# A change to a kernel

A Trainium2 kernel in raw Bass. Each change is traced through the code before it is run; then its result is given, and at the end why.

## The inputs

From the reference program:

~~~python
kernel_name = 'mk_conv_preact_d2_conv_nhwc128_r4_c935c3'
~~~

The reference program's inputs, by name, type and shape:

~~~text
x: float32 [16, 32, 32, 32]
L0_conv_ln_w: float32 [32]
L0_conv_ln_b: float32 [32]
L0_conv_Wq: float32 [32, 128]
L0_conv_Wk: float32 [32, 128]
L0_conv_Wv: float32 [32, 128]
L0_conv_Wg: float32 [32, 128]
L0_conv_bg: float32 [128]
L0_conv_Wo: float32 [128, 32]
L0_conv_bo: float32 [32]
L1_conv_alpha_in: float32 [1]
L1_conv_beta_in: float32 [1]
L1_conv_W_la: float32 [32, 32]
L1_conv_b_la: float32 [32]
L1_conv_W_ga: float32 [32, 32]
L1_conv_b_ga: float32 [32]
L1_conv_W_lb: float32 [32, 32]
L1_conv_b_lb: float32 [32]
L1_conv_W_gb: float32 [32, 32]
L1_conv_b_gb: float32 [32]
L1_conv_alpha_o: float32 [1]
L1_conv_beta_o: float32 [1]
L1_conv_W_go: float32 [32, 32]
L1_conv_b_go: float32 [32]
L1_conv_W_lo: float32 [32, 32]
L1_conv_b_lo: float32 [32]
~~~

## The kernel

This version passes the check below. Parts that the changes do not touch are left out, as marked.

~~~python
import concourse.bass as bass
from concourse import mybir
from contextlib import ExitStack
f32 = mybir.dt.float32
f16 = mybir.dt.float16
bf16 = mybir.dt.bfloat16
ACT = mybir.ActivationFunctionType
ALU = mybir.AluOpType
AX = mybir.AxisListType
N, L, D, H, C = 16, 32, 32, 8, 16
A2, A4 = 4, 8
SB = 4
NS = L // SB
QS = SB * A4
COLS = QS * N
HP = H // 2
EPS = 1e-5
HI, LO = 0, 1
def build(nc, x, ln_w, ln_b, Wq, Wk, Wv, Wg, bg, Wo, bo, al_in, be_in, W_la, b_la, W_ga, b_ga,
          W_lb, b_lb, W_gb, b_gb, al_o, be_o, W_go, b_go, W_lo, b_lo, out):
    ctx = ExitStack()
    with ctx:
        def sb(name, shape, dt=f32):
            return ctx.enter_context(nc.sbuf_tensor(name, shape, dt))
        sem_names = {}
        def sem(name):
            s = ctx.enter_context(nc.semaphore(name))
            sem_names[name] = s
            return s
        x_tok = sb("x_tok", [128, A2, L, D])
        xT = sb("xT", [128, NS * COLS])
        zc = sb("zc", [128, 2, A2, SB, D])
# ... lines 33 to 35 left out
        znT = sb("znT", [128, 2, COLS], f16)
# ... lines 37 to 42 left out
        PT = PP[:, 1]
# ... lines 44 to 49 left out
        ident = sb("ident", [128, 128])
# ... lines 51 to 53 left out
        allsum = sb("allsum", [128, 2, 128])
# ... lines 55 to 57 left out
        wkT = sb("wkT", [128, D])
        wqTm = S_sb[:, 0:16].rearrange("p q a n -> p (q a n)").rearrange("p (h m) -> p h m", h=H)
# ... lines 60 to 74 left out
        gn_mv = sb("gn_mv", [128, 2, D])
# ... lines 76 to 81 stand in the diff
        ln_ve = sb("ln_ve", [128, 2, A2 * SB])
        ln_rs = sb("ln_rs", [128, 2, A2 * SB])
# ... lines 84 to 92 stand in the diff
        b1_r = sb("b1_r", [128, 2, 2, 2, D])
        b1_s = sb("b1_s", [128, 3, 2, 2, D], bf16)
        B1 = sb("B1", [128, 2, A2, 2, D], bf16)
        ones_bf = sb("ones_bf", [128, 128], bf16)
        ones_col = sb("ones_col", [128, 1])
        col = sb("col", [128, 16])
        g2 = sb("g2", [128, 12, N])
        ksum = sb("ksum", [128, 2, 8])
        ksum2 = sb("ksum2", [128, 2])
        (Bgo, Blo, Ain, Bin, Aout, Bout, V, RV, SC, KR, KS, KT, CV, T0, BGH, RW) = range(16)
        z1 = [t_sb[:, k].rearrange("p q h i -> p (q h i)").rearrange("p (a n b) -> p a n b", a=A4, n=N)
              for k in (HI, LO)]
        z1f = [v.rearrange("p (f n b) -> p f n b", f=A4, n=4)
               for v in (zc[:, :, :, :, :].rearrange("p k a b d -> p (k a b d)"), sq[:, :])]
# ... lines 107 to 120 left out
        tg = tg[:, 0:4096]
# ... lines 122 to 128 stand in the diff
        PS = [ctx.enter_context(nc.psum_tensor(f"PS{i}", [128, 512], f32)) for i in range(8)]
# ... lines 130 to 133 left out
        bank_w = PS[7]
        x_in = [sem(f"x_in{i}") for i in range(A2)]
        wts_in = sem("wts_in")
        wts2_in = sem("wts2_in")
        zeros_w = sem("zeros_w")
        zeros_z = sem("zeros_z")
        sq_ok = sem("sq_ok")
# ... lines 141 to 150 stand in the diff
        ln_0 = sem("ln_0")
# ... lines 152 to 156 left out
        zbd_ld = sem("zbd_ld")
        zT_mm = sem("zT_mm")
        zT_ok = sem("zT_ok")
# ... lines 160 to 164 left out
        s_mm = sem("s_mm")
# ... lines 166 to 182 left out
        x1_st = sem("x1_st")
# ... lines 184 to 192 stand in the diff
        bbd_ld = [sem("bbd_ld0"), sem("bbd_ld1")]
        k_mm = sem("k_mm")
        k_cp = sem("k_cp")
        k_sq = sem("k_sq")
        k_st = sem("k_st")
        kT_ld = [sem(f"kT_ld{g}") for g in range(4)]
        go_mm = sem("go_mm")
        go_th = sem("go_th")
        k_ok = sem("k_ok")
        ks_mm = sem("ks_mm")
        lo_mm = sem("lo_mm")
        lo_s = sem("lo_s")
        lo_g = sem("lo_g")
        x2_ok = [sem("x2_ok0"), sem("x2_ok1")]
        x2_mm = sem("x2_mm")
        x2_cp = [sem("x2_cp0"), sem("x2_cp1")]
# ... lines 209 to 215 stand in the diff
            v = ap.unsqueeze(axis)
            return v.to_broadcast([n if i == axis else s for i, s in enumerate(v.shape)])
        def wait_zn(engine, j):
# ... lines 219 to 225 left out
        def sp_store(sp, j, par):
            wait_zn(sp, j)
            sp.dma_start(zn_dram.rearrange("n f s e m -> (n f) s (e m)")[:, bass.ds(j, 1)],
# ... lines 229 to 234 stand in the diff
            if not last:
# ... lines 236 to 352 left out
        def pool_period(pool, j, par, tail=True, LN=True, stats=True):
# ... lines 354 to 361 left out
            if LN:
                pool_ln_back(pool, j + 1, 1 - par)
# ... lines 364 to 374 stand in the diff
            nc.gpsimd.memset(ident[:, :], 0.0).then_inc(zeros_z, 1)
            nc.gpsimd.memset(seqsum[:, :], 1.0 / (L * L)).then_inc(zeros_z, 1)
            nc.gpsimd.memset(headmask[:, :], 1.0).then_inc(zeros_z, 1)
            nc.gpsimd.memset(chsum[:, :], 0.0).then_inc(zeros_z, 1)
# ... lines 379 to 390 left out
            for k in range(A2):
                if k:
                    pool.wait_ge(zeros_z, 10 + k)
                nc.gpsimd.affine_select(out=chn, in_=chn, compare_op=ALU.not_equal, fill=1.0 / (L * L), base=-D * k,
                                        pattern=[[0, A2], [-1, D]], channel_multiplier=1).then_inc(zeros_z, 1)
            nc.gpsimd.tensor_copy(ident16[:, :], ident[:, :]).then_inc(zeros_z, 1)
# ... lines 397 to 404 stand in the diff
            for j in range(3):
# ... lines 406 to 409 left out
            for j in range(NS - 1, NS + 2):
                pool_period(pool, j, j % 2, tail=j <= NS, LN=j < NS - 1)
# ... lines 412 to 422 stand in the diff
            act.wait_ge(ln_v, LV * j + 2)
            nc.scalar.activation(sq[:, 0:512], zc[:, par].rearrange("p e b d -> p (e b d)"),
                                 ACT.Square).then_inc(ln_a, 1)
        def act_ln_high(act, j, par, half):
            if isinstance(j, int) and j == 0:
                act.wait_ge(ln_0, 6)
            else:
                act.wait_ge(ln_z, LZ * (j - 1) + 6)
            if not isinstance(j, int) or j >= 2:
# ... lines 432 to 439 stand in the diff
                    nc.scalar.copy(u_sb[:, :, 4 * k:4 * k + 4].rearrange("p h q i -> p q h i"),
                                   bank_u(k)[:, :].rearrange("p (q h i) -> p q h i", q=4, h=H)).then_inc(u_ok, 1)
# ... lines 442 to 452 left out
            def exps(ks):
                for k in ks:
                    act.wait_ge(s_sub, 4 * j + k + 1)
                    v = S_sb[:, 8 * k:8 * k + 8].rearrange("p q a n -> p (q a n)")
                    nc.scalar.activation(v, v, ACT.Exp).then_inc(s_exp, 1)
            def gates(ks):
                for k in ks:
                    act.wait_ge(g_mm, HP * j + k + 1)
                    nc.scalar.activation(th[:, par, k], bank_tg(H + k)[:, :], ACT.Tanh, bias=bg_h[:, k:k + 1],
                                         scale=0.5).then_inc(g_th, 1)
            def PT_copy(k):
                act.wait_ge(pt_mm, 4 * s + k + 1)
                nc.scalar.copy(PT[:, 8 * k:8 * k + 8].rearrange("p q m -> p (q m)"),
# ... lines 466 to 476 stand in the diff
            if LN:
# ... lines 478 to 480 left out
            if A:
                t_high(range(H))
            if LN:
# ... lines 484 to 490 stand in the diff
                gates((2,))
                exps((3,))
# ... lines 493 to 511 stand in the diff
                              0.25).then_inc(wprep_a, 1)
            for g in range(A2):
                rows = slice(D * g, D * g + D)
                nc.scalar.copy(Wg_bd[rows, HI, :, g], wg_in[rows]).then_inc(wprep_a, 1)
            for g in range(A2):
# ... lines 517 to 523 stand in the diff
                for i in range(2):
# ... lines 525 to 536 stand in the diff
                for f in range(A4):
                    if g == 0 and f in (3, 7):
                        z1_high(2 + f // 4)
                    i = A4 * g + f
                    act.wait_ge(pj_mm, i + 1)
                    if i >= 3:
                        act.wait_ge(pj_ok, 2 * (i - 2))
                    nc.scalar.activation(gt[i % 3].rearrange("p a m c -> p (a m c)"), PS[i % 3][:, 0:256],
# ... lines 545 to 551 stand in the diff
                    if h == 0 and g >= 2:
                        act.wait_ge(k_st, 16 * (g - 1))
                    dst = k_sb.rearrange("p (s c m) -> p s c m", s=2, c=8)[:, g % 2, 4 * h:4 * h + 4]
# ... lines 555 to 561 left out
            gates(2)
# ... lines 563 to 569 stand in the diff
                    nc.scalar.activation(tg[:, 512 * j:512 * j + 512], PS[j % 3][:, :], ACT.Tanh,
                                         bias=col[:, BGH:BGH + 1], scale=0.5).then_inc(go_th, 1)
            out_gates(range(0, 4))
# ... lines 573 to 580 stand in the diff
                act.wait_ge(x2_mm, i + 1)
                nc.scalar.copy(out_tok[:, :, SB * i:SB * i + SB].rearrange("p e b d -> p b e d"),
                               PS[1 + i % 3][:, :].rearrange("p (b e d) -> p b e d", b=SB, e=A2)).then_inc(x2_cp[0], 1)
        def dve_ln_centre(dve, j, par):
            z = zc[:, par].rearrange("p e b d -> p (e b) d")
            if isinstance(j, int) and j == 0:
                dve.wait_ge(ln_0, 2)
            else:
                dve.wait_ge(ln_z, LZ * (j - 1) + 2)
            nc.vector.tensor_reduce(ln_mu[:, par], z, op=ALU.add, axis=AX.X).then_inc(ln_v, 1)
            dve.wait_ge(ln_v, LV * j + 1)
            nc.vector.scalar_tensor_tensor(out=z, in0=bcast(ln_mu[:, par], 2, D), scalar=-1.0 / D, in1=z,
                                           op0=ALU.mult, op1=ALU.add).then_inc(ln_v, 1)
        def dve_ln_rstd(dve, j, par):
            dve.wait_ge(ln_a, LA * j + 1)
            nc.vector.tensor_reduce(ln_var[:, par], sq[:, 0:512].rearrange("p (t d) -> p t d", d=D), op=ALU.add,
                                    axis=AX.X).then_inc(ln_v, 1)
            dve.wait_ge(ln_v, LV * j + 3)
            nc.vector.tensor_scalar(ln_ve[:, par], ln_var[:, par], 1.0 / D, EPS, ALU.mult, ALU.add).then_inc(ln_v, 1)
# ... lines 600 to 618 left out
        def dve_period(dve, j, par, tail=True, B=True, A=True, LN=True, stats=True):
# ... lines 620 to 656 left out
            if B:
                dve.wait_ge(w_mm, s + 1)
# ... lines 659 to 720 stand in the diff
            zero(Wg_bd[:, :, :, :, :].rearrange("p k h e c -> p (k h e c)").bitcast(f32))
            zero(Wv_bd[:, :, :, :].rearrange("p h e c -> p (h e c)"))
            zero(b1_in[:, :, :, :].rearrange("p k m d -> p (k m d)")).then_inc(zeros_w, 1)
# ... lines 724 to 734 left out
            nc.vector.tensor_copy(gn_mv[:, :, :].rearrange("p k d -> p (k d)"), PS[0][:, 0:2 * D]).then_inc(gn_ok, 1)
            dve.wait_ge(gn_ok, 6)
            nc.vector.tensor_tensor(gn_tmp[:, 0], gn_mv[:, 0], gn_mv[:, 0], ALU.mult).then_inc(gn_ok, 1)
# ... lines 738 to 750 stand in the diff
            dve.wait_ge(wts_in, WTS)
# ... lines 752 to 782 stand in the diff
                dve.wait_ge(ln_0, n)
            nc.vector.tensor_tensor(zf, zf, bcast(b_bc[:, :], 1, A2 * SB), ALU.add).then_inc(ln_0, 1)
# ... lines 785 to 795 stand in the diff
            for j in range(NS - 1, NS + 2):
                dve_period(dve, j, j % 2, tail=j <= NS, A=j < NS, LN=j < NS - 1)
            dve_stats(dve, NS - 1)
            def step(n, ins):
                ins.then_inc(g2_ok, 1)
                dve.wait_ge(g2_ok, n)
# ... lines 802 to 808 left out
            step(5, nc.vector.tensor_scalar(g2[:, 5], g2[:, 8], EPS, None, ALU.add))
# ... lines 810 to 840 stand in the diff
                    dve.wait_ge(k_mm, 2 * (g - 1))
# ... lines 842 to 844 left out
                for m, dst in ((0, a_buf), (1, b_buf)):
# ... lines 846 to 854 stand in the diff
            dve.wait_ge(k_cp, 8)
# ... lines 856 to 866 stand in the diff
            kstep(8, nc.vector.tensor_tensor(col[:, KT:KT + 1], col[:, T0:T0 + 1], col[:, Bout:Bout + 1], ALU.add))
            kstep(9, nc.vector.tensor_tensor(col[:, V:V + 1], col[:, KT:KT + 1], col[:, RW:RW + 1], ALU.mult))
            kstep(10, nc.vector.tensor_tensor(col[:, T0:T0 + 1], col[:, V:V + 1], col[:, Blo:Blo + 1], ALU.add))
# ... lines 870 to 881 stand in the diff
                dve.wait_ge(x2_mm, i + 1)
# ... lines 883 to 885 left out
        def mm(o, l, r, start=True, stop=True):
            return nc.tensor.matmul(o, l, r, start=start, stop=stop)
# ... lines 888 to 891 left out
        def pe_znT(pe, j, par):
            wait_zn(pe, j)
            if not isinstance(j, int) or j >= 3:
                pe.wait_ge(x1_ok, j - 2)
            zt = bank_w[:, :].bitcast(f16)
            tok = zn_tok[:, par].rearrange("p e d b k -> p (e d) b k")
            for k in (HI, LO):
                for b in range(SB):
                    at = 128 * (SB * k + b)
                    last = nc.tensor.transpose(zt[:, at:at + 128], tok[:, :, b, k], ident16[:, :])
            last.then_inc(zT_mm, 1)
        def pe_t(pe, j):
            pe.wait_ge(zT_ok, j + 1)
            for h in range(H):
                if h >= 3:
                    pe.wait_ge(t_lo, H * j + h - 2)
                elif not isinstance(j, int) or j >= 1:
                    pe.wait_ge(g_th, HP * (j - 1) + h + 2)
                split_mm(bank_tg(h)[:, :], [A_bd[:, k, h].rearrange("p e d -> p (e d)") for k in (HI, LO)],
                         [znT[:, k] for k in (HI, LO)]).then_inc(t_mm, 1)
        def pe_gate(pe, j, ks):
            for k in ks:
                if k < 3:
                    pe.wait_ge(t_lo, H * j + H - 2 + k)
                else:
                    pe.wait_ge(g_th, HP * j + 1)
                split_mm(bank_tg(H + k)[:, :],
                         [Wg_bd[:, p, 2 * k:2 * k + 2].rearrange("p h e c -> p (h e c)") for p in (HI, LO)],
                         [znT[:, p] for p in (HI, LO)]).then_inc(g_mm, 1)
# ... lines 921 to 934 left out
        def pe_PT(pe, s, ks):
            for k in ks:
                pe.wait_ge(p_lo, 4 * s + k + 1)
                if k >= 2:
                    pe.wait_ge(pt_ok[k % 2], 2 * s + 1)
                for q in range(8 * k, 8 * k + 8):
                    last = nc.tensor.transpose(bank_b(k)[:, :].bitcast(f16)[:, 128 * (q % 8):128 * (q % 8) + 128],
                                               P2[:, q].rearrange("p k m -> p (k m)"), ident16[:, :])
                last.then_inc(pt_mm, 1)
# ... lines 944 to 966 left out
        def pe_out(pe, s, ks):
            for k in ks:
                pe.wait_ge(o_ok, HP * s + k + 1)
                last = mm(bank_w[:, :], Wo_h[:, k].rearrange("p e d -> p (e d)"), og[:, k], k == 0, k == HP - 1)
            if ks[-1] == HP - 1:
# ... lines 972 to 980 stand in the diff
                pe_u(pe, s, par, half)
# ... lines 982 to 995 left out
        def _(pe):
# ... lines 997 to 1002 left out
            for i in range(NS):
                if i >= 2:
                    pe.wait_ge(xT_ok, i - 1)
                for b in range(SB):
                    last = nc.tensor.transpose(PS[2 + i % 2][:, 128 * b:128 * b + 128], x_perm[:, SB * i + b].rearrange("p e d -> p (e d)"), ident[:, :])
                last.then_inc(xT_mm, 1)
                if i == 1:
# ... lines 1010 to 1048 stand in the diff
                    zz = [z1[p][:, f, 4 * g:4 * g + 4].rearrange("p n b -> p (n b)") for p in (HI, LO)]
                    W = [W1_bd[:, p].rearrange("p k e m d -> p (k e m d)") for p in (HI, LO)]
# ... lines 1051 to 1081 left out
            out_gates(range(0, 4))
# ... lines 1083 to 1108 stand in the diff
                    at = 128 * (SB * i + b)
                    last = nc.tensor.transpose(PS[1 + i % 3][:, 128 * b:128 * b + 128], x2[:, at:at + 128], ident[:, :])
                last.then_inc(x2_mm, 1)
# ... lines 1112 to 1133 left out
~~~

## The check

Each version is built for the chip and then run in the instruction-level simulator with its race detector on. The run must end, and the outputs must be finite and agree with the reference within bounds. A version can fail by a data race, a semaphore race, a deadlock, NaN or inf, wrong values, a read of memory that it has not written, or a refusal by the build. The simulator fills memory that was never written with NaN and refuses most reads of bytes that still belong to an earlier tile. The race detector takes semaphore waits and drains, with what follows from them, as order. Queue order serves between TensorE's matmuls and transposes, except in the row-tile case below; on another engine it does not order a compute instruction's write after an earlier compute instruction's read, whatever the distance. It also counts as data races, when nothing orders them, two engines on one PSUM bank and 32-partition quadrant, reads included; two matmuls from different row tiles of one tiling mode into one bank and quadrant; and two Pool instructions in which different Q7 cores both read or both write the same 16 partitions, the cores being counted from each operand's start partition. A wait on an engine's compute instruction covers its earlier compute instructions. Most reads of SBUF or PSUM bytes last written under another tensor's name are refused, padding included.

## Change 1, to the kernel above

~~~diff
--- before.py
+++ after.py
@@ -76,6 +76,7 @@
         gn_tmp = sb("gn_tmp", [128, 3, D])
         gn_r = sb("gn_r", [128, D])
         gn_sh = sb("gn_sh", [128, D])
+        scrap = sb("scrap", [128, 1])
         minus_half = sb("minus_half", [128, D])
         ln_mu = sb("ln_mu", [128, 2, A2 * SB])
         ln_var = sb("ln_var", [128, 2, A2 * SB])
@@ -84,9 +85,8 @@
         st1 = sb("st1", [128, 2, NS, N])
         w1_in = sb("w1_in", [128, A2, D])
         w2_in = sb("w2_in", [64, A2, D])
-        W1_f = sb("W1_f", [128, 2, 2, D])
+        w12_f = sb("w12_f", [128, 192])
         W1_bd = sb("W1_bd", [128, 2, 2, A2, 2, D], f16)
-        W2_f = sb("W2_f", [128, 2, D])
         Wgo_bd = sb("Wgo_bd", [128, 2, A2, D], f16)
         Wlo_bd = sb("Wlo_bd", [128, A2, D])
         b1_in = sb("b1_in", [128, 2, 2, D])
@@ -122,7 +122,7 @@
         half_n = lambda v, u: v[:, L // 2 * (u % 2):L // 2 * (u % 2) + L // 2, 4 * (u // 2):4 * (u // 2) + 4]
         unit = lambda v, u: half_n(v.rearrange("p (b n f) -> p b n f", n=N, f=A4), u).rearrange("p b n f -> p b (n f)")
         kT_bnf = kT.rearrange("p (f n b) -> p b n f", f=A4, n=N)
-        bank_lo = lambda u: PS[(7, 0, 3, 4, 5, 6, 7, 0)[u]]
+        bank_lo = lambda u: PS[(7, 0, 3, 4, 5, 6, 7, 0)[PE_UNITS.index(u)]]
         out_tok = u_sb[:, :, :, :].rearrange("p h q i -> p (h q i)").rearrange("p (a b d) -> p a b d", a=A2, b=L)
         zn_dram = nc.dram_tensor("zn_dram", [N, A4, NS, A2, D * SB * 2], f16, kind="Internal").ap()
         k_dram = nc.dram_tensor("k_dram", [D, A4, A2, N * L], f32, kind="Internal").ap()
@@ -141,10 +141,12 @@
         sqred = sem("sqred")
         gn_ok = sem("gn_ok")
         rsq = sem("rsq")
+        rsq_k = sem("rsq_k")
         gn_mm = sem("gn_mm")
         wT_mm = sem("wT_mm")
         wprep = sem("wprep")
         wprep_a = sem("wprep_a")
+        wprep_p = sem("wprep_p")
         xp_ok = sem("xp_ok")
         xT_mm = sem("xT_mm")
         xT_ok = sem("xT_ok")
@@ -184,9 +186,9 @@
         g2_ok = sem("g2_ok")
         g2_mm = sem("g2_mm")
         bbd_z = sem("bbd_z")
-        z1_m = sem("z1_m")
+        z1_m = [sem("z1_m0"), sem("z1_m1")]
         z1_h = sem("z1_h")
-        z1_l = sem("z1_l")
+        z1_l = [sem("z1_l0"), sem("z1_l1")]
         pj_mm = sem("pj_mm")
         pj_th = sem("pj_th")
         pj_ok = sem("pj_ok")
@@ -209,7 +211,9 @@
         out_st = sem("out_st")
         LZ, LV, LA = 7, 4, 2
         LOOPS = (NS - 4) // 2
-        POOL_UNITS = (0, 1, 2, 4)
+        PE_UNITS = (0, 2, 4, 1, 3, 5, 6, 7)
+        UNITS = (0, 2, 4, 1, 6, 3, 5, 7)
+        POOL_UNITS = (0, 2, 1, 3)
         NZ_MASKS, NZ_Z = 15, 3
         WTS, WTS2 = 16 * 11, 16 * 16
         def bcast(ap, axis, n):
@@ -229,6 +233,8 @@
                          zn_tok[:, par].rearrange("p e d b k -> p (e d b k)").unsqueeze(1)).then_inc(zn_st[par], 16)
         def sp_period(sp, j, par, half, last=False):
             sp.wait_ge(zT_ok, j + 1)
+            if isinstance(j, int) and j in (1, 2):
+                sp.wait_ge(s_mm, 4 * j)
             for e in range(A2):
                 rows = slice(D * e, D * e + D)
                 sp.dma_start(zbd[rows, e], znT[rows]).then_inc(zbd_ld, 16)
@@ -364,11 +370,70 @@
                 pool_ln_low(pool, j + 1, 1 - par)
             if tail:
                 pool_plo(pool, j - 1, (0, 1, 2, 3))
+        def z1_norm(engine, ops, g, done):
+            for n in range(4 * g, 4 * g + 4):
+                ops.tensor_scalar(z1f[g % 2][:, :, n % 4], xT[:, :].rearrange("p (b f n) -> p f b n", f=A4, n=N)[:, :, :, n],
+                                  g2[:, 10, n:n + 1], g2[:, 11, n:n + 1], ALU.mult, ALU.add).then_inc(done, 1)
+        def z1_low(engine, ops, g, done):
+            halves = 2 if g == 0 else 1
+            for k in range(halves):
+                fs = slice(A4 // halves * k, A4 // halves * (k + 1))
+                engine.wait_ge(z1_h, g + k + 1 + (g > 0))
+                ops.tensor_tensor(z1[LO][:, fs, 4 * g:4 * g + 4], z1f[g % 2][:, fs], z1[HI][:, fs, 4 * g:4 * g + 4],
+                                  ALU.subtract).then_inc(done, 1)
+        def pool_weights2(pool):
+            zeros = lambda v: nc.gpsimd.memset(v, 0.0)
+            zeros(B1[:, :, :, :, :].rearrange("p k e m d -> p (k e m d)").bitcast(f32))
+            zeros(W1_bd[:, :, :, :, :, :].rearrange("p l k e m d -> p (l k e m d)").bitcast(f32))
+            zeros(Wgo_bd[:, :, :, :].rearrange("p l e d -> p (l e d)").bitcast(f32))
+            zeros(Wlo_bd[:, :, :].rearrange("p e d -> p (e d)"))
+            nc.gpsimd.memset(ones_bf[:, :], 1.0)
+            nc.gpsimd.memset(ones_col[:, :], 1.0)
+            nc.gpsimd.memset(allsum[:, 0], 1.0 / (A2 * N * D))
+            nc.gpsimd.memset(allsum[:, 1], 1.0 / (N * L * L * D)).then_inc(wprep_p, 1)
+            pool.wait_ge(wts2_in, WTS2)
+            pool.wait_ge(wprep_p, 1)
+            nc.gpsimd.tensor_scalar(b1_in[:, 1], b1_in[:, 1], 0.5, None, ALU.mult).then_inc(wprep_p, 1)
+            n = 2
+            rest = b1_in[:, :, :, :]
+            for r in range(3):
+                pool.wait_ge(wprep_p, n)
+                nc.gpsimd.tensor_copy(b1_s[:, r], rest).then_inc(wprep_p, 1)
+                n += 1
+                pool.wait_ge(wprep_p, n)
+                if r < 2:
+                    nc.gpsimd.tensor_tensor(b1_r[:, r], rest, b1_s[:, r], ALU.subtract).then_inc(wprep_p, 1)
+                    n += 1
+                    rest = b1_r[:, r]
+            for r in range(3):
+                row = slice(32 * r, 32 * r + 1)
+                nc.gpsimd.tensor_copy(B1[row, :, :, :, :].rearrange("p k e m d -> p k e (m d)"),
+                                      bcast(b1_s[row, r].rearrange("p k m d -> p k (m d)"), 2, A2)).then_inc(wprep_p, 1)
+            n += 3
+            pool.wait_ge(wprep_a, 1)
+            for g in range(A2):
+                rows = slice(D * g, D * g + D)
+                for kind in range(2):
+                    nc.gpsimd.tensor_copy(W1_bd[rows, HI, kind, g].rearrange("p m d -> p (m d)"),
+                                          w12_f[rows, 64 * kind:64 * kind + 64]).then_inc(wprep_p, 1)
+                nc.gpsimd.tensor_copy(Wgo_bd[rows, HI, g], w12_f[rows, 128:160]).then_inc(wprep_p, 1)
+                nc.gpsimd.tensor_copy(Wlo_bd[rows, g], w12_f[rows, 160:192]).then_inc(wprep_p, 1)
+            n += 16
+            pool.wait_ge(wprep_p, n)
+            for g in range(A2):
+                rows = slice(D * g, D * g + D)
+                for kind in range(2):
+                    nc.gpsimd.tensor_tensor(W1_bd[rows, LO, kind, g].rearrange("p m d -> p (m d)"),
+                                            w12_f[rows, 64 * kind:64 * kind + 64],
+                                            W1_bd[rows, HI, kind, g].rearrange("p m d -> p (m d)"),
+                                            ALU.subtract).then_inc(wprep_p, 1)
+                nc.gpsimd.tensor_tensor(Wgo_bd[rows, LO, g], w12_f[rows, 128:160], Wgo_bd[rows, HI, g],
+                                        ALU.subtract).then_inc(wprep_p, 1)
+            assert n + 12 == WPREP2
+            pool.wait_ge(wprep_p, WPREP2)
+        WPREP2 = 1 + 1 + 5 + 3 + 16 + 12
         @block.gpsimd
         def _(pool):
-            def rsqrt(sem_in, n, dst, src):
-                pool.wait_ge(sem_in, n)
-                nc.gpsimd.tensor_tensor(dst, src, minus_half[:, 0:dst.shape[-1]], ALU.pow).then_inc(rsq, 1)
             nc.gpsimd.memset(minus_half[:, :], -0.5).then_inc(zeros_z, 1)
             seq = seqsum[:, :].rearrange("p (n f) -> p n f", f=A4)
             chn = chsum[:, :].rearrange("p (e c) -> p e c", c=D)
@@ -397,8 +462,8 @@
             nc.gpsimd.memset(zbd[:, :, :, :].rearrange("p e k c -> p (e k c)").bitcast(f32), 0.0).then_inc(zeros_z, 1)
             for k in range(2):
                 nc.gpsimd.memset(Z[:, k].rearrange("p f e d b k -> p (f e d b k)").bitcast(f32), 0.0).then_inc(zeros_z, 1)
-            rsqrt(gn_ok, 8, gn_r[:, :], gn_tmp[:, 1])
-            pool.wait_ge(gn_ok, 9)
+            pool_weights2(pool)
+            pool.wait_ge(gn_ok, 10)
             pool.wait_ge(wts_in, WTS)
             pool.wait_ge(ln_v, LV)
             nc.gpsimd.tensor_tensor(ln_rs[:, 0], ln_ve[:, 0], minus_half[:, 0:A2 * SB], ALU.pow).then_inc(ln_0, 1)
@@ -412,11 +477,18 @@
             nc.gpsimd.memset(bbd[1].rearrange("p n j c -> p (n j c)"), 0.0).then_inc(bbd_z, 1)
             pool.wait_ge(u_mm, 8 * NS)
             nc.gpsimd.memset(bbd[0].rearrange("p n j c -> p (n j c)"), 0.0).then_inc(bbd_z, 1)
-            rsqrt(g2_ok, 5, g2[:, 6], g2[:, 5])
-            rsqrt(g2_ok, 9, col[:, T0:T0 + 1], col[:, RV:RV + 1])
-            rsqrt(k_ok, 5, col[:, KR:KR + 1], col[:, RV:RV + 1])
+            pool.wait_ge(g2_ok, 15)
+            z1_norm(pool, nc.gpsimd, 1, z1_m[1])
+            pool.wait_ge(z1_l[0], 2)
+            z1_norm(pool, nc.gpsimd, 2, z1_m[1])
+            z1_low(pool, nc.gpsimd, 2, z1_l[1])
+            pool.wait_ge(z1_l[0], 3)
+            z1_norm(pool, nc.gpsimd, 3, z1_m[1])
+            z1_low(pool, nc.gpsimd, 3, z1_l[1])
+            pool.wait_ge(k_ok, 5)
+            nc.gpsimd.tensor_tensor(col[:, KR:KR + 1], col[:, RV:RV + 1], minus_half[:, 0:1], ALU.pow).then_inc(rsq_k, 1)
             for u in POOL_UNITS:
-                pool.wait_ge(lo_g, u + 1)
+                pool.wait_ge(lo_g, UNITS.index(u) + 1)
                 v = half_n(x2.rearrange("p (b n f) -> p b n f", n=N, f=A4), u)
                 nc.gpsimd.tensor_tensor(v, v, half_n(x1_nfb, u), ALU.add).then_inc(x2_ok[0], 1)
         def act_ln_square(act, j, par):
@@ -432,8 +504,18 @@
                 act.wait_ge(zn_st[par], 16 * half)
             nc.scalar.copy(zn_tok[:, par].rearrange("p e d b k -> p e b d k")[:, :, :, :, HI],
                            zc[:, par]).then_inc(ln_a, 1)
+        def act_znT(act, j):
+            if isinstance(j, int) and j in (1, 2):
+                act.wait_ge(zbd_ld, 64 * j)
+            act.wait_ge(zT_mm, j + 1)
+            src = bank_w[:, :].bitcast(f16).rearrange("p (k n f) -> p k f n", f=A4, n=N)
+            dst = znT[:, :, :].rearrange("p k c -> p (k c)").rearrange("p (k f n) -> p k f n", f=A4, n=N)
+            nc.scalar.copy(dst, src).then_inc(zT_ok, 1)
+        def j_is_late(j):
+            return not isinstance(j, int) or j >= 3
         def act_period(act, j, par, half, tail=True, B=True, A=True, LN=True):
             s, m = j - 2, j - 1
+            early = isinstance(j, int) and j < 2
             def u_copies(ks):
                 for k in ks:
                     act.wait_ge(u_mm, 8 * s + k + 1)
@@ -466,11 +548,8 @@
                                bank_b(k)[:, :].bitcast(f16)).then_inc(pt_ok[1], 1)
             if B:
                 PT_copy(1)
-            if A:
-                act.wait_ge(zT_mm, j + 1)
-                src = bank_w[:, :].bitcast(f16).rearrange("p (k n f) -> p k f n", f=A4, n=N)
-                dst = znT[:, :, :].rearrange("p k c -> p (k c)").rearrange("p (k f n) -> p k f n", f=A4, n=N)
-                nc.scalar.copy(dst, src).then_inc(zT_ok, 1)
+            if A and j_is_late(j):
+                act_znT(act, j)
             if B:
                 PT_copy(3)
                 u_copies(range(4))
@@ -484,7 +563,11 @@
                 act_ln_high(act, j + 1, 1 - par, half + par)
             if tail:
                 p_high(range(4))
-            if A:
+            if early:
+                gates(range(HP))
+                act_znT(act, j + 1)
+                exps(range(4))
+            elif A:
                 exps((0,))
                 gates((0, 1))
                 exps((1, 2))
@@ -493,19 +576,33 @@
                 gates((3,))
         @block.scalar
         def _(act):
+            act.wait_ge(zeros_z, 1)
+            nc.scalar.activation(scrap[:, 0:1], minus_half[:, 0:1], ACT.Sqrt, scale=-1.0)
             for e in range(A2):
                 act.wait_ge(x_in[e], 16)
                 if e >= 1:
                     act.wait_ge(sqred, e)
                 nc.scalar.activation(sq[:, :], x_tok[:, e].rearrange("p b d -> p (b d)"), ACT.Square).then_inc(sq_ok, 1)
                 nc.scalar.copy(x_perm[:, :, e], x_tok[:, e]).then_inc(xp_ok, 1)
-            for i in range(NS):
+            def xT_copy(i):
                 act.wait_ge(xT_mm, i + 1)
                 nc.scalar.copy(xT[:, COLS * i:COLS * i + COLS].rearrange("p (b f n) -> p b f n", f=A4, n=N),
                                PS[2 + i % 2][:, :].rearrange("p (b n f) -> p b f n", f=A4, n=N)).then_inc(xT_ok, 1)
+            for i in range(2):
+                xT_copy(i)
+            act.wait_ge(gn_ok, 9)
+            nc.scalar.activation(gn_r[:, :], gn_tmp[:, 2], ACT.Sqrt).then_inc(rsq, 1)
+            for i in range(2, 4):
+                xT_copy(i)
+            act.wait_ge(wT_mm, 3)
+            nc.scalar.mul(w12_f[:, 64:128], PS[6][:, 64:128], 0.5)
+            nc.scalar.copy(w12_f[:, 0:64], PS[6][:, 0:64])
+            nc.scalar.copy(w12_f[:, 128:192], PS[6][:, 128:192]).then_inc(wprep_a, 1)
+            for i in range(4, NS):
+                xT_copy(i)
             act.wait_ge(wts_in, WTS)
             nc.scalar.mul(bg_h[:, :], bg_in[:, :], 0.5).then_inc(wprep_a, 1)
-            act.wait_ge(wT_mm, 2)
+            act.wait_ge(wT_mm, 4)
             for g in range(A2):
                 rows = slice(D * g, D * g + D)
                 nc.scalar.mul(A_bd[rows, HI, :, g], PS[1][rows, 0:256].rearrange("p (h d) -> p h d", h=H),
@@ -517,7 +614,9 @@
                 rows = slice(D * g, D * g + D)
                 nc.scalar.copy(Wv_bd[rows, :, g], wv_in[rows]).then_inc(wprep_a, 1)
             act_ln_square(act, 0, 0)
+            nc.scalar.activation(scrap[:, 0:1], minus_half[:, 0:1], ACT.Tanh)
             act_ln_high(act, 0, 0, 0)
+            act_znT(act, 0)
             for j in range(3):
                 act_period(act, j, j % 2, j // 2, tail=j >= 1, B=j >= 2)
             with act.Fori(0, LOOPS) as it:
@@ -525,12 +624,22 @@
                     act_period(act, 2 * it + 3 + i, 1 - i, it + 1 + i)
             for j in range(NS - 1, NS + 2):
                 act_period(act, j, j % 2, j // 2, tail=j <= NS, A=j < NS, LN=j < NS - 1)
+            nc.scalar.activation(scrap[:, 0:1], minus_half[:, 0:1], ACT.Sqrt, scale=-1.0)
             act.wait_ge(x1_ok, NS)
             act.wait_ge(x1_st, 2 * (NS - 1))
             nc.scalar.activation(sqx[:, :], xT[:, (NS - 1) * COLS:], ACT.Square).then_inc(x1_sq, 1)
+            act.wait_ge(g2_ok, 12)
+            nc.scalar.activation(g2[:, 6], g2[:, 5], ACT.Sqrt).then_inc(rsq, 1)
+            nc.scalar.activation(scrap[:, 0:1], minus_half[:, 0:1], ACT.Tanh)
             def z1_high(g):
-                act.wait_ge(z1_m, 4 * (g + 1))
-                nc.scalar.copy(z1[HI][:, :, 4 * g:4 * g + 4], z1f[g % 2]).then_inc(z1_h, 1)
+                if g == 0:
+                    act.wait_ge(z1_m[0], 4)
+                else:
+                    act.wait_ge(z1_m[1], 4 * g)
+                halves = 2 if g == 0 else 1
+                for k in range(halves):
+                    fs = slice(A4 // halves * k, A4 // halves * (k + 1))
+                    nc.scalar.copy(z1[HI][:, fs, 4 * g:4 * g + 4], z1f[g % 2][:, fs]).then_inc(z1_h, 1)
             z1_high(0)
             z1_high(1)
             def gates(g):
@@ -545,7 +654,7 @@
                                          ACT.Tanh, scale=0.5).then_inc(pj_th, 1)
             def k_copies(g):
                 if g == 0:
-                    act.wait_ge(z1_l, 4)
+                    act.wait_ge(z1_l[1], 2)
                 for h in range(2):
                     i = 2 * g + h
                     act.wait_ge(k_mm, i + 1)
@@ -563,7 +672,7 @@
             k_copies(1)
             gates(3)
             k_copies(2)
-            act.wait_ge(g2_ok, 10)
+            act.wait_ge(g2_ok, 9)
             def out_gates(js):
                 for j in js:
                     act.wait_ge(go_mm, j + 1)
@@ -573,8 +682,8 @@
             k_copies(3)
             out_gates(range(4, 8))
             act.wait_ge(k_ok, 12)
-            for u in range(8):
-                act.wait_ge(lo_mm, u + 1)
+            for u in UNITS:
+                act.wait_ge(lo_mm, PE_UNITS.index(u) + 1)
                 nc.scalar.activation(unit(x2, u), bank_lo(u)[:, :].rearrange("p (b m) -> p b m", m=32),
                                      ACT.Identity, bias=col[:, CV:CV + 1], scale=col[:, KS:KS + 1]).then_inc(lo_s, 1)
             for i in range(0, NS, 2):
@@ -659,62 +768,9 @@
                 v = xT[:, bass.ds(s * COLS, COLS)]
                 nc.vector.scalar_tensor_tensor(out=v, in0=bank_w[:, :], scalar=bo_col[:, 0:1], in1=v,
                                                op0=ALU.add, op1=ALU.add).then_inc(x1_ok, 1)
+        WP1 = 3 + 3 + 4 + 4
         def zero(v):
             return nc.vector.memset(v, 0.0)
-        def dve_clear2(dve):
-            zero(B1[:, :, :, :, :].rearrange("p k e m d -> p (k e m d)").bitcast(f32))
-            zero(W1_bd[:, :, :, :, :, :].rearrange("p l k e m d -> p (l k e m d)").bitcast(f32))
-            zero(Wgo_bd[:, :, :, :].rearrange("p l e d -> p (l e d)").bitcast(f32))
-            zero(Wlo_bd[:, :, :].rearrange("p e d -> p (e d)"))
-            nc.vector.memset(ones_bf[:, :], 1.0)
-            nc.vector.memset(ones_col[:, :], 1.0)
-            nc.vector.memset(allsum[:, 0], 1.0 / (A2 * N * D))
-            nc.vector.memset(allsum[:, 1], 1.0 / (N * L * L * D)).then_inc(zeros_w, 1)
-        def dve_weights2_high(dve):
-            dve.wait_ge(zeros_w, 2)
-            dve.wait_ge(wT_mm, 4)
-            for g in range(A2):
-                rows = slice(D * g, D * g + D)
-                for kind, scale in ((0, 1.0), (1, 0.5)):
-                    nc.vector.tensor_scalar(W1_bd[rows, HI, kind, g].rearrange("p m d -> p (m d)"),
-                                            PS[6][rows, 64 * kind:64 * kind + 64], scale, None,
-                                            ALU.mult).then_inc(wprep, 1)
-                nc.vector.tensor_copy(Wgo_bd[rows, HI, g], PS[6][rows, 128:160]).then_inc(wprep, 1)
-                nc.vector.tensor_copy(Wlo_bd[rows, g], PS[6][rows, 160:192]).then_inc(wprep, 1)
-        def dve_weights2_low(dve):
-            dve.wait_ge(wprep, WP1 + 16)
-            for g in range(A2):
-                rows = slice(D * g, D * g + D)
-                for kind, scale in ((0, 1.0), (1, 0.5)):
-                    nc.vector.scalar_tensor_tensor(out=W1_bd[rows, LO, kind, g].rearrange("p m d -> p (m d)"),
-                                                   in0=PS[6][rows, 64 * kind:64 * kind + 64], scalar=scale,
-                                                   in1=W1_bd[rows, HI, kind, g].rearrange("p m d -> p (m d)"),
-                                                   op0=ALU.mult, op1=ALU.subtract).then_inc(wprep, 1)
-                nc.vector.tensor_tensor(Wgo_bd[rows, LO, g], PS[6][rows, 128:160], Wgo_bd[rows, HI, g],
-                                        ALU.subtract).then_inc(wprep, 1)
-        def dve_biases2(dve):
-            dve.wait_ge(wts2_in, WTS2)
-            nc.vector.tensor_scalar(b1_in[:, 1], b1_in[:, 1], 0.5, None, ALU.mult).then_inc(wprep, 1)
-            n = WP1 + 16 + 12 + 1
-            rest = b1_in
-            for r in range(3):
-                dve.wait_ge(wprep, n)
-                nc.vector.tensor_copy(b1_s[:, r], rest if r else b1_in[:, :, :, :]).then_inc(wprep, 1)
-                n += 1
-                dve.wait_ge(wprep, n)
-                if r < 2:
-                    nc.vector.tensor_tensor(b1_r[:, r], rest if r else b1_in[:, :, :, :], b1_s[:, r],
-                                            ALU.subtract).then_inc(wprep, 1)
-                    n += 1
-                    rest = b1_r[:, r]
-            for r in range(3):
-                row = slice(32 * r, 32 * r + 1)
-                nc.vector.tensor_copy(B1[row, :, :, :, :].rearrange("p k e m d -> p k e (m d)"),
-                                      bcast(b1_s[row, r].rearrange("p k m d -> p k (m d)"), 2, A2)).then_inc(wprep, 1)
-            n += 3
-            return n
-        WP1 = 3 + 3 + 4 + 4
-        WPREP = WP1 + 16 + 12 + 1 + 5 + 3
         @block.vector
         def _(dve):
             zero(A_bd[:, :, :, :, :].rearrange("p k h e d -> p (k h e d)").bitcast(f32))
@@ -738,13 +794,26 @@
             dve.wait_ge(gn_ok, 7)
             nc.vector.scalar_tensor_tensor(out=gn_tmp[:, 1], in0=gn_mv[:, 1], scalar=EPS, in1=gn_tmp[:, 0],
                                            op0=ALU.add, op1=ALU.subtract).then_inc(gn_ok, 1)
+            dve.wait_ge(gn_ok, 8)
+            nc.vector.reciprocal(gn_tmp[:, 2], gn_tmp[:, 1]).then_inc(gn_ok, 1)
             dve.wait_ge(wT_mm, 1)
             nc.vector.tensor_copy(wqT[:, :, :], bcast(PS[4][:, 0:D], 1, A2)).then_inc(wprep, 1)
             nc.vector.tensor_copy(wkT[:, :], PS[4][:, D:2 * D]).then_inc(wprep, 1)
+            dve.wait_ge(rsq, 1)
+            nc.vector.scalar_tensor_tensor(out=gn_sh[:, :], in0=gn_mv[:, 0], scalar=-1.0, in1=gn_r[:, :],
+                                           op0=ALU.mult, op1=ALU.mult).then_inc(gn_ok, 1)
+            zf = zc[:, 0].rearrange("p e b d -> p (e b) d")
+            nc.vector.tensor_tensor(zc[:, 0], x_tok[:, :, 0:SB, :], bcast(bcast(gn_r[:, :], 1, SB), 1, A2),
+                                    ALU.mult).then_inc(ln_0, 1)
+            dve.wait_ge(ln_0, 1)
+            dve.wait_ge(gn_ok, 10)
+            nc.vector.tensor_tensor(zf, zf, bcast(gn_sh[:, :], 1, A2 * SB), ALU.add).then_inc(ln_0, 1)
+            dve_ln_centre(dve, 0, 0)
             dve.wait_ge(wprep, 1)
             dve.wait_ge(zeros_z, NZ_MASKS)
             nc.vector.tensor_tensor(wqTm, bcast(wqT[:, :, :].rearrange("p e d -> p (e d)"), 1, H),
                                     bcast(headmask[:, :], 2, 128), ALU.mult).then_inc(wprep, 1)
+            dve_ln_rstd(dve, 0, 0)
             nc.vector.tensor_tensor(a2mask[:, :], headmask[:, 0:A2], headmask[:, A2:H], ALU.add).then_inc(wprep, 1)
             dve.wait_ge(wprep, 4)
             nc.vector.tensor_scalar(a2mask[:, :], a2mask[:, :], 0.5, None, ALU.mult).then_inc(wprep, 1)
@@ -752,31 +821,18 @@
             dve.wait_ge(wprep, 5)
             nc.vector.tensor_tensor(Wo_h[:, :, :, :], bcast(wo_in[:, :, :], 2, A2),
                                     bcast(bcast(a2mask[:, :], 2, D), 1, HP), ALU.mult).then_inc(wprep, 1)
-            dve_clear2(dve)
-            dve.wait_ge(rsq, 1)
-            nc.vector.scalar_tensor_tensor(out=gn_sh[:, :], in0=gn_mv[:, 0], scalar=-1.0, in1=gn_r[:, :],
-                                           op0=ALU.mult, op1=ALU.mult).then_inc(gn_ok, 1)
-            zf = zc[:, 0].rearrange("p e b d -> p (e b) d")
-            nc.vector.tensor_tensor(zc[:, 0], x_tok[:, :, 0:SB, :], bcast(bcast(gn_r[:, :], 1, SB), 1, A2),
-                                    ALU.mult).then_inc(ln_0, 1)
-            dve.wait_ge(ln_0, 1)
-            dve.wait_ge(gn_ok, 9)
-            nc.vector.tensor_tensor(zf, zf, bcast(gn_sh[:, :], 1, A2 * SB), ALU.add).then_inc(ln_0, 1)
-            dve_ln_centre(dve, 0, 0)
-            dve.wait_ge(wprep_a, 5)
+            dve.wait_ge(wprep_a, 6)
             for g in range(A2):
                 rows = slice(D * g, D * g + D)
                 nc.vector.scalar_tensor_tensor(out=A_bd[rows, LO, :, g], in0=PS[1][rows, 0:256]
                                                .rearrange("p (h d) -> p h d", h=H), scalar=0.25,
                                                in1=A_bd[rows, HI, :, g], op0=ALU.mult,
                                                op1=ALU.subtract).then_inc(wprep, 1)
-            dve_ln_rstd(dve, 0, 0)
-            dve.wait_ge(wprep_a, 9)
+            dve.wait_ge(wprep_a, 10)
             for g in range(A2):
                 rows = slice(D * g, D * g + D)
                 nc.vector.tensor_tensor(Wg_bd[rows, LO, :, g], wg_in[rows], Wg_bd[rows, HI, :, g],
                                         ALU.subtract).then_inc(wprep, 1)
-            dve_weights2_high(dve)
             dve.wait_ge(ln_0, 3)
             for n, by in ((4, bcast(ln_rs[:, 0], 2, D)), (5, bcast(w_bc[:, :], 1, A2 * SB))):
                 nc.vector.tensor_tensor(zf, zf, by, ALU.mult).then_inc(ln_0, 1)
@@ -785,11 +841,8 @@
             dve.wait_ge(ln_a, LA)
             hl = zn_tok[:, 0].rearrange("p e d b k -> p e b d k")
             nc.vector.tensor_tensor(hl[:, :, :, :, LO], zc[:, 0], hl[:, :, :, :, HI], ALU.subtract).then_inc(ln_0, 1)
-            dve_weights2_low(dve)
             for j in range(3):
                 dve_period(dve, j, j % 2, tail=j >= 1, B=j >= 2, stats=False)
-                if j == 0:
-                    assert dve_biases2(dve) == WPREP
             with dve.Fori(0, LOOPS) as it:
                 for i in range(2):
                     dve_period(dve, 2 * it + 3 + i, 1 - i)
@@ -810,31 +863,20 @@
             step(6, nc.vector.reciprocal(g2[:, 7], g2[:, 5]))
             step(7, nc.vector.tensor_tensor(g2[:, 9], g2[:, 8], g2[:, 7], ALU.mult))
             step(8, nc.vector.tensor_reduce(col[:, V:V + 1], g2[:, 9], op=ALU.add, axis=AX.X))
+            nc.vector.tensor_scalar(col[:, BGH:BGH + 1], col[:, Bgo:Bgo + 1], 0.5, None, ALU.mult).then_inc(g2_ok, 1)
             dve.wait_ge(g2_mm, 2)
-            step(9, nc.vector.tensor_scalar(col[:, RV:RV + 1], PS[1][:, 0:1], EPS, None, ALU.add))
-            step(10, nc.vector.tensor_scalar(col[:, BGH:BGH + 1], col[:, Bgo:Bgo + 1], 0.5, None, ALU.mult))
-            dve.wait_ge(g2_mm, 3)
-            step(11, nc.vector.tensor_copy(col[:, RW:RW + 1], PS[2][:, 0:1]))
-            dve.wait_ge(rsq, 3)
-            step(12, nc.vector.tensor_tensor(col[:, SC:SC + 1], col[:, T0:T0 + 1], col[:, Ain:Ain + 1], ALU.mult))
-            step(13, nc.vector.tensor_scalar(g2[:, 10], g2[:, 6], col[:, SC:SC + 1], None, ALU.mult))
+            step(10, nc.vector.tensor_scalar(col[:, RV:RV + 1], PS[1][:, 0:1], EPS, None, ALU.add))
+            step(11, nc.vector.reciprocal(col[:, T0:T0 + 1], col[:, RV:RV + 1]))
+            step(12, nc.vector.tensor_scalar(g2[:, 5], g2[:, 7], col[:, T0:T0 + 1], None, ALU.mult))
+            dve.wait_ge(rsq, 2)
+            step(13, nc.vector.tensor_scalar(g2[:, 10], g2[:, 6], col[:, Ain:Ain + 1], None, ALU.mult))
             step(14, nc.vector.scalar_tensor_tensor(out=g2[:, 4], in0=g2[:, 2], scalar=-1.0, in1=g2[:, 10],
                                                     op0=ALU.mult, op1=ALU.mult))
             step(15, nc.vector.tensor_scalar(g2[:, 11], g2[:, 4], col[:, Bin:Bin + 1], None, ALU.add))
-            def z1_norm(g):
-                if g >= 2:
-                    dve.wait_ge(z1_l, g - 1)
-                for n in range(4 * g, 4 * g + 4):
-                    nc.vector.tensor_scalar(z1f[g % 2][:, :, n % 4], xT[:, :].rearrange("p (b f n) -> p f b n", f=A4, n=N)[:, :, :, n],
-                                            g2[:, 10, n:n + 1], g2[:, 11, n:n + 1], ALU.mult, ALU.add).then_inc(z1_m, 1)
-            def z1_low(g):
-                dve.wait_ge(z1_h, g + 1)
-                nc.vector.tensor_tensor(z1[LO][:, :, 4 * g:4 * g + 4], z1f[g % 2], z1[HI][:, :, 4 * g:4 * g + 4],
-                                        ALU.subtract).then_inc(z1_l, 1)
-            z1_norm(0)
-            z1_norm(1)
-            z1_low(0)
-            between = {1: (z1_norm, 2), 3: (z1_low, 1), 5: (z1_norm, 3), 7: (z1_low, 2), 9: (z1_low, 3)}
+            z1_norm(dve, nc.vector, 0, z1_m[0])
+            z1_low(dve, nc.vector, 0, z1_l[0])
+            dve.wait_ge(g2_mm, 3)
+            nc.vector.tensor_copy(col[:, RW:RW + 1], PS[2][:, 0:1]).then_inc(g2_ok, 1)
             for i in range(4 * A4):
                 g, f = divmod(i, A4)
                 if f == 0 and g >= 2:
@@ -846,9 +888,8 @@
                     nc.vector.scalar_tensor_tensor(out=dst[g % 2][:, A2 * f:A2 * f + A2], in0=gt[i % 3][:, :, m],
                                                    scalar=1.0, in1=lin[:, :, m], op0=ALU.add,
                                                    op1=ALU.mult).then_inc(pj_ok, 1)
-                if i in between:
-                    step_of, group = between[i]
-                    step_of(group)
+                if i == 0:
+                    z1_low(dve, nc.vector, 1, z1_l[0])
             def kstep(n, ins):
                 ins.then_inc(k_ok, 1)
                 dve.wait_ge(k_ok, n)
@@ -856,11 +897,11 @@
             dve.wait_ge(k_sq, 8)
             kstep(1, nc.vector.tensor_reduce(ksum2[:, :], ksum[:, :, :], op=ALU.add, axis=AX.X))
             dve.wait_ge(ks_mm, 1)
-            kstep(2, nc.vector.tensor_copy(g2[:, 0, 0:2], PS[1][:, 0:2]))
+            kstep(2, nc.vector.tensor_copy(g2[:, 0, 0:2], PS[7][:, 0:2]))
             kstep(3, nc.vector.tensor_tensor(col[:, T0:T0 + 1], g2[:, 0, 0:1], g2[:, 0, 0:1], ALU.mult))
             kstep(4, nc.vector.tensor_tensor(col[:, V:V + 1], g2[:, 0, 1:2], col[:, T0:T0 + 1], ALU.subtract))
             kstep(5, nc.vector.tensor_scalar(col[:, RV:RV + 1], col[:, V:V + 1], EPS, None, ALU.add))
-            dve.wait_ge(rsq, 4)
+            dve.wait_ge(rsq_k, 1)
             kstep(6, nc.vector.tensor_tensor(col[:, SC:SC + 1], col[:, KR:KR + 1], col[:, Aout:Aout + 1], ALU.mult))
             kstep(7, nc.vector.scalar_tensor_tensor(out=col[:, T0:T0 + 1], in0=g2[:, 0, 0:1], scalar=-1.0,
                                                     in1=col[:, SC:SC + 1], op0=ALU.mult, op1=ALU.mult))
@@ -870,12 +911,12 @@
             kstep(11, nc.vector.tensor_scalar(col[:, CV:CV + 1], col[:, T0:T0 + 1], 0.5, None, ALU.mult))
             kstep(12, nc.vector.tensor_scalar(col[:, KS:KS + 1], col[:, SC:SC + 1], 0.5, None, ALU.mult))
             dve.wait_ge(go_th, 8)
-            for u in range(8):
-                dve.wait_ge(lo_s, u + 1)
+            for i, u in enumerate(UNITS):
+                dve.wait_ge(lo_s, i + 1)
                 nc.vector.scalar_tensor_tensor(out=unit(x2, u), in0=unit(tg, u), scalar=1.0, in1=unit(x2, u),
                                                op0=ALU.add, op1=ALU.mult).then_inc(lo_g, 1)
                 if u not in POOL_UNITS:
-                    dve.wait_ge(lo_g, u + 1)
+                    dve.wait_ge(lo_g, i + 1)
                     v = half_n(x2.rearrange("p (b n f) -> p b n f", n=N, f=A4), u)
                     nc.vector.tensor_tensor(v, v, half_n(x1_nfb, u), ALU.add).then_inc(x2_ok[1], 1)
             for i in range(1, NS, 2):
@@ -972,9 +1013,14 @@
                 last.then_inc(w_mm, 1)
         def pe_period(pe, j, par, half, B=True, A=True):
             s = j - 2
-            if B:
-                pe_PT(pe, s, (0, 1))
-            if A:
+            if not B:
+                pe_t(pe, j)
+                pe_gate(pe, j, range(HP))
+                pe_znT(pe, j + 1, 1 - par)
+                pe_scores(pe, j, range(4))
+                return
+            pe_PT(pe, s, (0, 1))
+            if A and j_is_late(j):
                 pe_znT(pe, j, par)
             if B:
                 pe_PT(pe, s, (2, 3))
@@ -1010,39 +1056,41 @@
                     pe.wait_ge(gn_ok, 5)
                     mm(PS[0][:, 0:2 * D], seqsum[:, :], gn_sum[:, :, :].rearrange("p k d -> p (k d)")
                        ).then_inc(gn_mm, 1)
-                if i == 5:
-                    pe.wait_ge(wprep, 3)
-                    for h in range(H):
-                        last = mm(PS[1][:, D * h:D * h + D], wqTm[:, h], wkT[:, :])
-                    last.then_inc(wT_mm, 1)
-            pe.wait_ge(wts2_in, WTS2)
-            nc.tensor.transpose(PS[6][:, 0:128], w1_in[:, :, :].rearrange("p g d -> p (g d)"),
-                                ident[:, :]).then_inc(wT_mm, 1)
-            nc.tensor.transpose(PS[6][:, 128:192], w2_in[:, :, :].rearrange("p g d -> p (g d)"),
-                                ident[0:64, 0:64]).then_inc(wT_mm, 1)
+                if i == 3:
+                    pe.wait_ge(wts2_in, WTS2)
+                    nc.tensor.transpose(PS[6][:, 0:128], w1_in[:, :, :].rearrange("p g d -> p (g d)"),
+                                        ident[:, :]).then_inc(wT_mm, 1)
+                    nc.tensor.transpose(PS[6][:, 128:192], w2_in[:, :, :].rearrange("p g d -> p (g d)"),
+                                        ident[0:64, 0:64]).then_inc(wT_mm, 1)
+            pe.wait_ge(wprep, 3)
+            for h in range(H):
+                last = mm(PS[1][:, D * h:D * h + D], wqTm[:, h], wkT[:, :])
+            last.then_inc(wT_mm, 1)
             pe.wait_ge(xT_ok, NS)
             pe.wait_ge(wprep, WP1)
-            pe.wait_ge(wprep_a, 13)
+            pe.wait_ge(wprep_a, 14)
+            pe_znT(pe, 0, 0)
             for j in range(3):
-                if j == 2:
-                    pe.wait_ge(wprep, WPREP)
                 pe_period(pe, j, j % 2, 0, B=j == 2)
             with pe.Fori(0, LOOPS) as it:
                 for i in range(2):
                     pe_period(pe, 2 * it + 3 + i, 1 - i, it + i)
             for j in range(NS - 1, NS + 2):
                 pe_period(pe, j, j % 2, j // 2 - 1, A=j < NS)
+            pe.wait_ge(wprep_p, WPREP2)
             pe.wait_ge(g2_ok, 1)
             mm(PS[0][:, 0:2 * N], chsum[:, :], g2[:, 0:2].rearrange("p k n -> p (k n)")).then_inc(g2_mm, 1)
             pe.wait_ge(g2_ok, 8)
             mm(PS[1][:, 0:1], allsum[:, 0], col[:, V:V + 1]).then_inc(g2_mm, 1)
             mm(PS[2][:, 0:1], Wlo_bd[:, :, :].rearrange("p e d -> p (e d)"), ones_col[:, :]).then_inc(g2_mm, 1)
-            pe.wait_ge(g2_ok, 11)
+            pe.wait_ge(g2_ok, 10)
             def project(g):
                 for f in range(A4):
                     i = A4 * g + f
-                    if f == 0:
-                        pe.wait_ge(z1_l, g + 1)
+                    if f == 0 or i == A4 // 2:
+                        pe.wait_ge(z1_l[g // 2], (1 + f // 4, 3, 1, 2)[g])
+                    if i == 2:
+                        pe.wait_ge(g2_ok, 16)
                     if i >= 3:
                         pe.wait_ge(pj_ok, 2 * (i - 2))
                     o = PS[i % 3][:, :]
@@ -1083,26 +1131,20 @@
             triangle(3)
             out_gates(range(4, 8))
             def lo(u):
-                if u % 2 == 0:
-                    pe.wait_ge(kT_ld[u // 2], 64)
                 mm(bank_lo(u)[:, :], Wlo_bd[:, :, :].rearrange("p e d -> p (e d)"), half_n(kT_bnf, u)).then_inc(lo_mm, 1)
-            lo(0)
-            pe.wait_ge(go_th, 8)
-            lo(1)
-            pe.wait_ge(k_sq, 6)
-            lo(2)
-            lo(3)
             pe.wait_ge(k_ok, 1)
-            mm(PS[1][:, 0:2], allsum[:, 1], ksum2[:, :]).then_inc(ks_mm, 1)
-            pe.wait_ge(k_sq, 8)
-            lo(4)
-            lo(5)
-            pe.wait_ge(lo_s, 2)
-            lo(6)
-            lo(7)
-            pe.wait_ge(x2_ok[0], len(POOL_UNITS))
-            pe.wait_ge(x2_ok[1], 8 - len(POOL_UNITS))
+            mm(PS[7][:, 0:2], allsum[:, 1], ksum2[:, :]).then_inc(ks_mm, 1)
+            for u, engine_sem, n in ((0, k_ok, 2),
+                                     (2, go_th, 8),
+                                     (4, k_sq, 8), (1, k_sq, 8), (3, k_sq, 8), (5, k_sq, 8),
+                                     (6, lo_s, 1), (7, lo_s, 2)):
+                pe.wait_ge(engine_sem, n)
+                pe.wait_ge(kT_ld[u // 2], 64)
+                lo(u)
             for i in range(NS):
+                if i % 4 == 0:
+                    pe.wait_ge(x2_ok[0], 2 + i // 2)
+                    pe.wait_ge(x2_ok[1], 2 + i // 2)
                 if i >= 3:
                     pe.wait_ge(x2_cp[(i - 3) % 2], (i - 3) // 2 + 1)
                 for b in range(SB):
~~~

### Trace

1. The diff, in order.
 - Tensors: `scrap` is added; `w12_f` (768 B) replaces `W1_f` (512 B) and `W2_f` (256 B).
 - `bank_lo` is indexed through `PE_UNITS`; new `UNITS` and `POOL_UNITS`.
 - Semaphores: `rsq_k`, `wprep_p`; `z1_m` and `z1_l` are split in two.
 - `sp_period` gains an `s_mm` wait for j = 1, 2.
 - Second-layer weight prep moves from DVE to Pool (`pool_weights2`), fed by ACT through PS[6] and `w12_f`.
 - Two Pool `pow` calls become reciprocal plus ACT Sqrt; `KR` stays on Pool.
 - z1 groups 1 to 3 are normalised on Pool, and lows 2 and 3 also run there.
 - `act_znT` and `pe_znT` move one period earlier for j = 0, 1, 2.
 - DVE prologue, g2 steps and the `lo` units are reordered, and the `x2_ok` waits of the final transposes are split.

2. Group-norm chain. DVE waits `gn_ok` 8, and the reciprocal into `gn_tmp[:, 2]` makes 9. ACT waits 9, writes `gn_r` and sets `rsq` 1. DVE waits `rsq` 1, and `gn_sh` makes 10. DVE and Pool both wait 10. Could ACT block here while PE needs `xT_ok`? PE issues the `gn_mm` matmul at i = 1, and only i = 2 waits `xT_ok` 1, which `xT_copy(0)` supplies earlier. Closed.

3. `wT_mm`. Its old values were 1 for PS[4], 2 for A, and 3 and 4 for PS[6]. Now PS[6] takes 2 and 3 at i = 3, and A takes 4 after the loop. ACT waits 3 for PS[6] and 4 for PS[1]. PE at i = 4 needs `xT_ok` 3, which ACT gives before waiting `wT_mm` 3. The issue of value 1 is in left-out lines.

4. Prologue counts. `wprep_a`: w12 makes 1, `bg_h` 2, A_bd 3..6, Wg 7..10, Wv 11..14. The waits 6, 10 and 14 agree. `wprep`: wqT and wkT 2, wqTm 3, a2mask 4 and 5, Wo_h 6, A low 10, Wg low 14 = WP1.
 The early `dve_ln_rstd` waits `ln_a` 1. ACT reaches it after `wT_mm` 4, which needs `wprep` 3, issued before rstd. No cycle.

5. `pool_weights2`. `wprep_p`: memsets 1, scale 2, then the residue loop 3, 4, 5, 6, 7. Rows make 10, high copies 26, lows 38 = WPREP2, so the assert holds.
 Do different Q7 cores meet on one partition? A full memset puts partitions 32..47 on core 2, while a row operand starting at 32 puts them on core 0. The waits on `wprep_p` 1 and 7 and the closing `pool.wait_ge(wprep_p, WPREP2)` separate full-width from row-start work. All row instructions start at 32g and use the same cores.
 `b1_in` padding is memset by DVE and the rows loaded by DMA; `wts2_in` covers the load. How that DMA waits for `zeros_w` is in left-out lines, unchanged.
 Pool reads only SBUF here; the Trainium skill's PSUM page says GpSimd cannot touch PSUM, and ACT's copies into `w12_f` respect that. The 0.5 scale falls on columns 64:128, matching kind 1. PE now waits WPREP2 before any tail matmul reads these weights.

6. `scrap` is only written, by ACT, with semaphore waits on later ACT results between writes. Its first input needs `zeros_z` 1, the first Pool memset, and -0.5 times -1 is positive.

7. Early znT. PE: znT(0) before the loop; period 0 does t(0), gates, znT(1), scores(0); period 1 does znT(2). Period 2 skips it, because `j_is_late(2)` is false; period 3 resumes.
 Could ACT overwrite `znT` while the zbd DMAs read it? `act_znT(1)` waits `zbd_ld` 64 = four DMAs of 16, and `act_znT(2)` waits 128. The DMA page of the Trainium skill makes the full count the sign of completion. PE's t and gate reads precede `zT_mm` j+1 in the queue.
 Could SP overwrite `zbd` under scores(0)? `sp.wait_ge(s_mm, 4 * j)` gives 4 and 8. From j = 3 on, the znT transpose again follows the scores.
 bank_w: `pe_t(j)` waits `zT_ok` j+1 before znT(j+1) rewrites it.

8. Cycle from step 7? znT(1) needs LN(1) before scores(0). ACT does `act_ln_high(j + 1)` before gates and exps, and Pool does ln_back and ln_low before its `pool_plo` tail. Whether DVE finishes LN(1) before its score subtraction is in left-out lines 620 to 656; no printed line shows a cycle.

9. g2 steps. BGH makes 9, RV 10, reciprocal 11, `g2[:, 5]` 12. ACT waits 12 and takes Sqrt into `g2[:, 6]`, `rsq` 2; DVE makes 13..15. The product of reciprocals under one root equals the old product of two rsqrts. PE waits 10, so PS[1] is read before project i = 1, and waits 16 before i = 2 writes PS[2]. `RW` is copied after z1_low(0), which waits only on ACT highs, so there is no cycle.

10. z1 groups. `z1_h`: group 0 gives 1 and 2, then 3, 4, 5; the formula `g + k + 1 + (g > 0)` gives the same. ACT waits `z1_m[1]` 4, 8, 12. Pool norm(2) rewrites z1f[0] after `z1_l[0]` 2, and norm(3) rewrites z1f[1] after 3; those also cover ACT's reads.
 DVE's low(1) runs after i = 0, needing `z1_h` 3, which ACT issues before gates(0). ACT at f = 7 waits norm(3), which needs low(1): supplied. PE waits 1 then 2 on `z1_l[0]`, 3 for g = 1, and 1, 2 on `z1_l[1]`. `k_copies(0)` waits `z1_l[1]` 2, which implies every low.

11. `lo` units. Banks in PE order: u0 7, u2 0, u4 3, u1 4, u3 5, u5 6, u6 7, u7 0. PS[7] first carries the ks matmul after `k_ok` 1, read by kstep 2, and u0 waits `k_ok` 2. u6 waits `lo_s` 1 (u0 read) and u7 `lo_s` 2 (u2 read). u4 onward wait `k_sq` 8. ACT's fifth unit is u6, needing `lo_mm` 7, and PE needs only `lo_s` 1 for it. No cycle.

12. Final transposes. i = 0..3 read b 0..15, that is u = 0, 2, 4, 6. Pool's first two are 0 and 2; DVE's first two are 4 and 6. The waits of 2 then 4 on each semaphore match. PS[3] at i = 2 was read for u4 before `x2_ok[1]` 2.

13. Weighing. Every printed count and reuse closes. The riskiest new access is ACT's early rewrite of `znT` under the SP reads, closed by `act.wait_ge(zbd_ld, 64 * j)`, with its partner for `zbd` closed by the `s_mm` wait. The residual doubt is the unseen DVE order of step 8, where a hang could hide. The forecast is a pass.

Verdict before the run: it passes the check (chance of passing: 80 in 100).

### Result

The version passed the check.

## Why change 1 passed

A near version failed with a data race:

~~~text
RaceCondition: Single-core race (core 0)
WRITE(znT) without proper synchronization with prior op READ(znT) that updates zbd_ld to 16, but this WRITE only waited on zbd_ld >= 0. The prior op is SDMA packets on HWDGE queue of SP (qSPDynamicHW) engines 0,1,2,3,4,5,6,7,8,9,10,11,12,13,14,15 (#32 on engine 0).
Prior Instruction I-88 :  SP DMACopy wait:S[zT_ok]>=1 out=[dt.float16@zbd_set:[[4096, 32], [1, 1024]]] in=[dt.float16@znT_set:[[1024, 32], [1, 1024]]] queue=qSPDynamicHW mode=Copy oob_is_err=True cce_op=AluOpType.bypass single_packet=False ant_dge_precooked=False  update:S[zbd_ld]+=16
[cut]
~~~

From that version to this one:

~~~diff
--- before.py
+++ after.py
@@ -506,4 +506,6 @@
                            zc[:, par]).then_inc(ln_a, 1)
         def act_znT(act, j):
+            if isinstance(j, int) and j in (1, 2):
+                act.wait_ge(zbd_ld, 64 * j)
             act.wait_ge(zT_mm, j + 1)
             src = bank_w[:, :].bitcast(f16).rearrange("p (k n f) -> p k f n", f=A4, n=N)
~~~

The change moves the copy into `znT` a period earlier. `act_znT(act, j + 1)` now runs inside early period j, while SP's four copies `sp.dma_start(zbd[rows, e], znT[rows]).then_inc(zbd_ld, 16)` of period j may still be reading `znT`.

`zT_mm` orders only PE's own reads: its t and gate matmuls precede the transpose for j + 1 in the queue. It says nothing about the DMAs, which start on the same `zT_ok`.

What keeps it right is `act.wait_ge(zbd_ld, 64 * j)` for j in (1, 2). Four DMAs of 16 per period make 64 and 128, the full counts. The near version differs only by lacking those two lines, and its message names this pair: a write of `znT` that "only waited on zbd_ld >= 0" against the SP copy out of `znT` that raises `zbd_ld` to 16.

The rule comes from the message, that a compute engine's write needs a wait covering the earlier read by SP's DMA, and from the Trainium skill's DMA page, that only the full increment of a DMA's semaphore shows that all its data has landed.

The partner hazard, SP refilling `zbd` under the score matmuls, is met by `sp.wait_ge(s_mm, 4 * j)`; no run of a version without it is shown.

On a chip. No chip run of this version is shown, and a pass in the simulator leaves that open.

The trace in hindsight. Step 7 decided it: it asked whether ACT could overwrite `znT` under the zbd DMAs and closed it with `zbd_ld` 64 and 128, the wait whose absence the near run shows failing. One count is false: step 1 says two Pool `pow` calls become reciprocal plus ACT Sqrt, but the diff drops three (`gn_r`, `g2[:, 6]` and `T0`), the last two sharing one Sqrt, as step 9 has it; the verdict did not rest on that count. Recounted: `wprep_p` 1, 2, 7, 10, 26, 38; `wprep_a` 2, 6, 10, 14; `z1_h` 1 to 5; the `lo` banks 7, 0, 3, 4, 5, 6, 7, 0. Step 8 rested on left-out DVE lines, and steps 3 and 5 each named a left-out line; the pass settles these doubts for the simulator only.

To carry over. When a copy into a buffer is moved earlier, list every reader of the old contents, DMAs included, and check that the copy waits for each DMA's full completion count, not only for the matmuls that read the same buffer.
